# A change to a kernel

A Trainium2 kernel in Tile. Each change is traced through the code before it is run; then its result is given, and at the end why.

## The inputs

The reference program's inputs, by name, type and shape:

~~~text
x: float32 [4, 512, 256]
ctx_1024: float32 [4, 1024, 256]
mask_1x1xSxS2_ik0: int32 [1, 1, 512, 1024]
L0_attn_w_qkv: float32 [256, 3072]
L0_attn_w_o: float32 [1024, 256]
L0_attn_log_p: float32 [16, 1, 1]
L0_attn_log_a: float32 [16, 1, 1]
L0_attn_w1: float32 [32, 32]
L0_attn_b1: float32 [32]
L0_attn_w2: float32 [32, 16]
L0_attn_b2: float32 [16]
L0_xattn_Wq: float32 [256, 256]
L0_xattn_Wk: float32 [256, 256]
L0_xattn_Wv: float32 [256, 256]
L0_xattn_Wo: float32 [256, 256]
L0_xattn_bo: float32 [256]
L0_ffn_Wq: float32 [256, 512]
L0_ffn_Wk: float32 [256, 512]
L0_ffn_Ws: float32 [256, 40]
L0_ffn_Wd: float32 [256, 40]
L0_ffn_Wv: float32 [5, 256, 64]
L0_ffn_Wo: float32 [5, 64, 256]
L1_attn_W_qkv: float32 [768, 256]
L1_attn_W_o: float32 [256, 256]
L1_xattn_w_q: float32 [256, 256]
L1_xattn_b_q: float32 [256]
L1_xattn_w_k: float32 [256, 256]
L1_xattn_b_k: float32 [256]
L1_xattn_w_v: float32 [256, 256]
L1_xattn_b_v: float32 [256]
L1_xattn_w_o: float32 [256, 256]
L1_xattn_b_o: float32 [256]
L1_ffn_gate_w: float32 [32, 256]
L1_ffn_gate_bias: float32 [32]
L1_ffn_w_gate: float32 [32, 128, 256]
L1_ffn_w_up: float32 [32, 128, 256]
L1_ffn_w_down: float32 [32, 256, 128]
L1_ffn_sh_gate: float32 [256, 256]
L1_ffn_sh_up: float32 [256, 256]
L1_ffn_sh_down: float32 [256, 256]
~~~

## The kernel

This version passes the check below. Parts that the changes do not touch are left out, as marked.

~~~python
from contextlib import ExitStack
import numpy as np
import concourse.bass as bass
import concourse.tile as tile
from concourse import mybir
from concourse.masks import make_identity
F32 = mybir.dt.float32
BF16 = mybir.dt.bfloat16
I32 = mybir.dt.int32
AF = mybir.ActivationFunctionType
ALU = mybir.AluOpType
AX = mybir.AxisListType
PSUM = bass.MemoryType.PSUM
P = 128
B, S, D = 4, 512, 256
NT = B * S // P
TB = S // P
SC = 1024
H = 16
FH, FE, FD = 8, 5, 64
E, NX = 32, 34
# ... lines 22 to 26 left out
def t_(pool, shape, dtype, tag, bufs=None):
    return pool.tile(list(shape), dtype, name=tag, tag=tag, bufs=bufs)
def layernorm_T(k, work, b, xnT):
    nc = k.nc
    mv = t_(work, [P, TB, 2], F32, "ln_mv", 2)
    for i in range(TB):
        st = t_(work, [P, 6], F32, "ln_st", 2)
        nc.vector.bn_stats(out=st, in_=k.x[:, b * TB + i, :])
        nc.vector.bn_aggr(out=mv[:, i, :], in_=st)
    rstd = t_(work, [P, TB], F32, "ln_rstd", 2)
    nc.vector.tensor_scalar(rstd, mv[:, :, 1], EPS, None, ALU.add)
    nc.gpsimd.tensor_tensor(rstd, rstd, k.mhalf[:, 0:TB], ALU.pow)
    for i in range(TB):
        xn = t_(work, [P, D], F32, "ln_xn", 2)
        nc.vector.tensor_scalar(
            xn, k.x[:, b * TB + i, :], mv[:, i, 0:1], rstd[:, i : i + 1], ALU.subtract, ALU.mult
        )
        tp = k.ps()
        for c in range(2):
            nc.tensor.transpose(tp[:, c * P : (c + 1) * P], xn[:, c * P : (c + 1) * P], k.ident)
        nc.scalar.copy(
            xnT[:, :, i * P : (i + 1) * P], tp[:, 0:256].rearrange("p (c t) -> p c t", c=2)
        )
def proj(k, out, lhsT, rhs, start=True, stop=True):
    for c in range(2):
        k.nc.tensor.matmul(
            out, lhsT=lhsT(c), rhs=rhs(c), start=start and c == 0, stop=stop and c == 1
        )
def add_to_x(k, tok, y):
    k.nc.vector.tensor_tensor(k.x[:, tok, :], k.x[:, tok, :], y, ALU.add)
def l0_attn(k, a):
    nc = k.nc
    with ExitStack() as ctx:
        wp = ctx.enter_context(k.tc.tile_pool(name="a0_w", bufs=1))
        work = ctx.enter_context(k.tc.tile_pool(name="a0_work", bufs=1))
        dp = ctx.enter_context(k.tc.tile_pool(name="a0_dram", bufs=1, space=bass.MemoryType.DRAM))
        hpp = ctx.enter_context(k.tc.tile_pool(name="a0_hp", bufs=1, space=PSUM))
        ring = ctx.enter_context(k.tc.tile_pool(name="a0_ring", bufs=6, space=PSUM))
        k.ps = lambda: t_(ring, [P, 512], F32, "ps")
        wv = load(k, wp, a, "l0a_wv", eng=nc.scalar)
        cs = load(k, wp, a, "l0a_cs")
        w1s, w1k, w2, b1, pab = (load(k, wp, a, "l0a_" + n) for n in ("w1s", "w1k", "w2", "b1", "pab"))
        wo = load(k, wp, a, "l0a_wo", eng=nc.scalar)
        sp = t_(wp, [P, 2], F32, "sp")
        nc.vector.tensor_scalar(sp, pab[:, 0:2], -1.0, None, ALU.mult)
        sq = t_(wp, [P, 2], F32, "sq")
        nc.vector.tensor_tensor(sq, sp, pab[:, 0:2], ALU.min)
# ... lines 74 to 80 stand in the diff
        kerm = t_(wp, [P, S], F32, "kerm")
        nc.vector.tensor_scalar(kerm, ker, pab[:, 2:3], None, ALU.add)
# ... lines 83 to 92 stand in the diff
        def turned(b, side, g):
            w = t_(work, [P, 2, 2, P], F32, "wqk", 3)
            nc.sync.dma_start(out=w, in_=a["l0a_wqk"][:, side, g])
            xnT = xnTs[b]
            tc_ = t_(work, [P, 2, S], F32, "rope_c", 1)
            ts_ = t_(work, [P, 2, S], F32, "rope_s", 1)
            for half in range(2):
                ps = k.ps()
                proj(k, ps, lambda c: w[:, half, c, :], lambda c: xnT[:, c, :])
                nc.vector.tensor_tensor(tc_[:, half], ps, cs[:, 0, :], ALU.mult)
                nc.vector.tensor_tensor(ts_[:, half], ps, cs[:, 1, :], ALU.mult)
            nc.gpsimd.tensor_tensor(qk[:, side, 0, g, :], tc_[:, 0], ts_[:, 1], ALU.subtract)
            nc.gpsimd.tensor_tensor(qk[:, side, 1, g, :], tc_[:, 1], ts_[:, 0], ALU.add)
        def values(b, i, n):
            ps = k.ps()
            proj(
                k, ps, lambda c: xnTs[b][:, c, i * P : (i + 1) * P],
                lambda c: wv[:, c, n * 512 : (n + 1) * 512],
            )
            nc.scalar.copy(v[:, i, n * 512 : (n + 1) * 512], ps)
        def scores(b, ib, g0, ng):
            n = (ib + 1) * P
            if g0 == 0:
                scr[b, ib] = t_(dp, [P, H, n], F32, f"scr{ib}", 2)
            ps = [k.ps() for _ in range(4)]
            for g in range(ng):
                for half in range(2):
                    for r in range(4):
                        rows = slice(r * 32, r * 32 + 32)
                        nc.tensor.matmul(
                            ps[r][:, g * n : (g + 1) * n],
                            lhsT=qk[rows, 0, half, g0 + g, ib * P : (ib + 1) * P],
                            rhs=qk[rows, 1, half, g0 + g, :n],
                            start=half == 0, stop=half == 1, tile_position=(r * 32, 0),
                        )
            heads = scr[b, ib].rearrange("i (g r) j -> i r g j", r=4)
            for r in range(4):
                sc = t_(work, [P, 512], F32, "sc", 6)
                if r % 2:
                    nc.vector.tensor_scalar(sc[:, : ng * n], ps[r][:, : ng * n], 0.125, None, ALU.mult)
                else:
                    nc.scalar.mul(sc[:, : ng * n], ps[r][:, : ng * n], 0.125)
                nc.sync.dma_start(
                    out=heads[:, r, g0 : g0 + ng, :],
                    in_=sc[:, : ng * n].rearrange("i (g j) -> i g j", g=ng),
                )
        def fetch(b, ib):
            n = (ib + 1) * P
            of = scr.pop((b, ib)).rearrange("(q g i) h j -> q (i h) g j", q=4, g=4)
            sts[b, ib] = []
            for q in range(4):
                st = t_(work, [P, 4, S - P + P * (ib % 2)], F32, f"st{ib % 2}", 4)
                nc.sync.dma_start(out=st[:, :, :n], in_=of[q])
                sts[b, ib].append(st)
        def hidden(b, ib, g):
            n = ib * P + 8 * g + 8
            s = sts[b, ib][g // 4][:, g % 4, :]
# ... lines 150 to 168 stand in the diff
                    rp[half * 64 : half * 64 + 64, :n], lhsT=w2, rhs=hd[:, half, :n],
                    start=True, stop=True,
                )
            nc.vector.tensor_tensor(s[:, :n], rp[:, :n], s[:, :n], ALU.add)
            if g % 8 == 0:
                shifts[b, ib, g // 8] = t_(work, [P, 8], F32, "nmax", 3)
            nc.vector.tensor_reduce(
                shifts[b, ib, g // 8][:, g % 8 : g % 8 + 1], s[:, :n], AX.X, ALU.max, negate=True
            )
        def softmax(b, ib, half):
            shift = shifts.pop((b, ib, half))
            den = t_(work, [P, 8], F32, "den", 2)
            for j in range(8):
                g = half * 8 + j
                n = ib * P + 8 * g + 8
                s = sts[b, ib][g // 4][:, g % 4, :]
                nc.scalar.activation(
                    s[:, :n], s[:, :n], AF.Exp, bias=shift[:, j : j + 1], accum_out=den[:, j : j + 1]
                )
                if g < 15:
                    nc.gpsimd.memset(s[:, n : (ib + 1) * P], 0.0)
            nc.vector.reciprocal(den, den)
            for j in range(8):
# ... lines 192 to 224 stand in the diff
                nc.scalar.copy(oT, op)
            else:
                nc.vector.tensor_tensor(oT, op, oT, ALU.add)
        def rows(b, ib):
            oT = oTs.pop((b, ib))
            sts.pop((b, ib))
# ... lines 231 to 237 stand in the diff
            out = [(1.5, lambda: norm(b))]
            return out + [(3.6, lambda s=s, g=g: turned(b, s, g)) for g in range(4) for s in range(2)]
        def value_list(b):
            return [(1.8, lambda i=i, n=n: values(b, i, n)) for i in range(TB) for n in range(2)]
        def score_list(b, ib):
            ng = (4, 2, 1, 1)[ib]
# ... lines 244 to 299 stand in the diff
    nh, nkb = nk // 512, nk // P
    n, ng = nkb, 4 * B
    ahead = n + 2
    batch, mx, pts, avs, uns, tps, oTs = {}, {}, {}, {}, {}, {}, {}
    def scores(g, s):
        b, c = divmod(g, 4)
        qT, kT, _ = batch[b]
        qb, kh = divmod(s, nh)
        if s == 0:
            mx[g] = t_(work, [P, TB, nh, 4], F32, "mx", 3)
        w = (qb + 1) * P if causal else 512
        ps = [k.ps() for _ in range(4)]
        for h in range(4):
            nc.tensor.matmul(
                ps[h][:, :w],
                lhsT=qT[h * 32 : h * 32 + 32, c, qb * P : (qb + 1) * P],
                rhs=kT[h * 32 : h * 32 + 32, c, kh * 512 : kh * 512 + w],
                start=True, stop=not causal, tile_position=(h * 32, 0),
# ... lines 318 to 323 left out
        for h in range(4):
            to = mx[g][:, qb, kh, h : h + 1]
            if mask_q is None:
                nc.vector.tensor_reduce(to, ps[h][:, :w], AX.X, ALU.max)
            else:
                junk = t_(work, [P, 512], BF16, "junk", 2)
                nc.vector.tensor_tensor_reduce(
                    out=junk, in0=ps[h], in1=mask_q[:, qb, kh * 512 : kh * 512 + 512],
                    scale=1.0, scalar=-3.0e38, op0=ALU.add, op1=ALU.max, accum_out=to,
                )
    def fold(g):
        b, c = divmod(g, 4)
        qT = batch[b][0]
        m = mx.pop(g)
# ... lines 338 to 344 left out
        tp = k.ps()
# ... lines 346 to 350 left out
    def attend(g, kb):
        b, c = divmod(g, 4)
        qT, kT, _ = batch[b]
# ... lines 354 to 356 left out
        ps = [k.ps() for _ in range(4)]
# ... lines 358 to 364 left out
        for h in range(0 if plain else 4):
            if causal:
                to, m = ps[h][:, 0:P], k.behind
            else:
                to, m = ps[h], mask_kT[:, kb, :]
            nc.tensor.matmul(to, lhsT=k.identb, rhs=m, start=False, stop=True)
        pT = t_(work, [P, 4, 512], F32, "pT", 3)
        for h in range(4):
            nc.scalar.activation(pT[:, h, :w], ps[h][:, :w], AF.Exp)
        pts[g, kb] = pT
    def output(g, kb):
        b, c = divmod(g, 4)
        v = batch[b][2]
        q0 = kb * P if causal else 0
        pT = pts.pop((g, kb))
        if kb == 0:
            avs[g] = t_(k.avp, [P, 512], F32, "av")
        for h in range(4):
            nc.tensor.matmul(
                avs[g][h * 32 : h * 32 + 32, q0:],
                lhsT=v[:, kb, (c * 4 + h) * 32 : (c * 4 + h) * 32 + 32],
                rhs=pT[:, h, : S - q0], start=kb == 0, stop=kb == nkb - 1,
                tile_position=(0, h * 32),
            )
        if kb == nkb - 1:
            uns[g] = t_(work, [P, 512], F32, "un", 2)
            nc.scalar.copy(uns[g], avs.pop(g))
    def divide(g):
        un = uns.pop(g)
        tp = k.ps()
        for qb in range(TB):
            nc.tensor.transpose(tp[:, qb * P : (qb + 1) * P], un[:, qb * P : (qb + 1) * P], k.ident)
        tp = tp.rearrange("p (x e) -> p x e", e=32)
        rec = t_(work, [P, 16, 1], F32, "rec", 2)
        nc.vector.reciprocal(rec, tp[:, :, 16:17])
        on = t_(work, [P, 16, 32], F32, "on", 2)
        nc.vector.tensor_tensor(on, tp, rec.to_broadcast([P, 16, 32]), ALU.mult)
        tps[g] = on
    def turn(g):
        b, c = divmod(g, 4)
        on = tps.pop(g)
        tp = k.ps()
        for qb in range(TB):
            nc.tensor.transpose(
                tp[:, qb * P : (qb + 1) * P],
                on[:, qb * 4 : qb * 4 + 4, :].rearrange("p h e -> p (h e)"), k.ident,
            )
        if c == 0:
            oTs[b] = t_(work, [P, 4, S], F32, "oT", 2)
        nc.scalar.copy(oTs[b][:, c, :], tp)
    def rows(b):
        oT = oTs.pop(b)
        for i in range(TB):
            y_rows(b, i, oT[:, :, i * P : (i + 1) * P])
    todo = {}
    def at(t, f, *x):
        todo.setdefault(t, []).append((f, x))
    def begin(b):
        qT, kT, v, units = prep(b)
        batch[b] = qT, kT, v
        return units
    with k.tc.manual_schedule(engines={mybir.EngineType.PE}):
        for u in begin(0):
            u()
        for g in range(ng):
            at(g * n - 1, fold, g)
            at((g + 1) * n + 1, divide, g)
            at((g + 1) * n + 2, turn, g)
            if g % 4 == 3:
                at((g + 1) * n + 3, rows, g // 4)
        for b in range(1, B):
            t0, t1 = (b - 1) * 4 * n + 1, b * 4 * n - ahead
            def spread(b=b, t0=t0, t1=t1):
                units = begin(b)
                for i, u in enumerate(units):
                    at(t0 + i * (t1 - t0) // len(units), u)
            at(t0 - 1, spread)
        for t in range(-ahead, ng * n + 4):
            if 0 <= t < ng * n:
                attend(*divmod(t, n))
            for f, x in todo.pop(t, ()):
                f(*x)
            if t + ahead < ng * n:
                scores(*divmod(t + ahead, n))
            if 1 <= t <= ng * n:
                output(*divmod(t - 1, n))
def pools16(k, ctx, name):
    wp = ctx.enter_context(k.tc.tile_pool(name=name + "_w", bufs=1))
    work = ctx.enter_context(k.tc.tile_pool(name=name + "_work", bufs=1))
# ... lines 454 to 466 stand in the diff
        ve = v.rearrange("p b (h e) -> p (b h) e", e=32)
        k.nc.gpsimd.memset(ve[:, :, 17:32], 0.0)
        k.nc.gpsimd.memset(ve[:, :, 16:17], 1.0)
        out.append(v)
    return out
def heads_of(v, e):
    return v.rearrange("p a (h e) -> p a h e", e=e)
def pools(k, ctx, name):
    wp = ctx.enter_context(k.tc.tile_pool(name=name + "_w", bufs=1))
    work = ctx.enter_context(k.tc.tile_pool(name=name + "_work", bufs=1))
    k.big = ctx.enter_context(k.tc.tile_pool(name=name + "_big", bufs=3, space=PSUM))
    k.small = ctx.enter_context(k.tc.tile_pool(name=name + "_small", bufs=2, space=PSUM))
    k.ps = lambda: t_(k.small, [P, 512], F32, "small")
    return wp, work
def load(k, wp, a, name, dtype=F32, eng=None):
    w = t_(wp, a[name].shape, dtype, name)
    (eng or k.nc.sync).dma_start(out=w, in_=a[name])
    return w
def xattn(k, a, pre, masked):
    nc = k.nc
    with ExitStack() as ctx:
        wp, work = pools16(k, ctx, pre)
        wq, wk, wv, wo, bqk = (
            load(k, wp, a, pre + n) for n in ("wq", "wk", "wv", "wo", "bqk")
        )
        bv = load(k, wp, a, pre + "bv") if masked else None
        vs = padded_v(k, wp, SC // P)
# ... lines 494 to 499 left out
        def prep(b):
            cT = t_(work, [P, 2, SC], F32, "cT", 1)
            nc.sync.dma_start(out=cT, in_=a["ctxT"][:, b])
            xnT = t_(work, [P, 2, S], F32, "xnT", 2)
            kT = t_(work, [P, 4, SC], F32, "kT", 2)
            v = vs[b % 2]
            qT = t_(work, [P, 4, S], F32, "qT", 2)
# ... lines 507 to 515 left out
            def values(kb):
                ps = k.ps()
                for j in range(2):
                    proj(
                        k, ps[:, j * D : (j + 1) * D],
                        lambda i: cT[:, i, (kb + j) * P : (kb + j + 1) * P], lambda i: wv[:, i, :],
                    )
                to = heads_of(v[:, kb : kb + 2, :], 32)[:, :, :, 0:16]
                of = heads_of(ps.rearrange("p (a c) -> p a c", a=2), 16)
                if masked:
                    for j in range(2):
                        nc.vector.tensor_tensor(
                            to[:, j], of[:, j], bv.rearrange("p (h e) -> p h e", e=16), ALU.add
                        )
                else:
                    nc.vector.tensor_copy(to, of)
# ... lines 532 to 537 left out
            units = [lambda: layernorm_T(k, work, b, xnT)]
# ... lines 539 to 547 left out
        heads16(k, work, prep, SC, y_rows, mask_q=mask_q, mask_kT=mask_kT)
def masks(k, wp, work, a, scale):
# ... lines 550 to 567 left out
    ps = k.ps()
    for i in range(SC // P):
        nc.tensor.matmul(ps, lhsT=ones, rhs=mask_kT[:, i, :], start=i == 0, stop=i == SC // P - 1)
    nc.vector.tensor_scalar(scale, ps, SC - 0.5, 0.25, ALU.is_lt, ALU.mult)
    big = t_(work, [P, 1, S], F32, "un", 2)
# ... lines 573 to 579 left out
def l1_attn(k, a):
    nc = k.nc
    with ExitStack() as ctx:
        wp, work = pools16(k, ctx, "l1a")
        wqk, wv, wo, tab, one16 = (
# ... lines 585 to 587 left out
        def prep(b):
            xnT = t_(work, [P, 2, S], F32, "xnT", 2)
            qk = [t_(work, [P, 4, S], F32, n, 2) for n in ("qT", "kT")]
            v = vs[b % 2]
            def turned(side, c):
# ... lines 593 to 602 left out
                else:
                    nc.vector.scalar_tensor_tensor(
                        qk[1][:, c, :], t[:, 0], one16[:, 0:1], t[:, 1], ALU.add, ALU.add
                    )
            def values(i):
                ps = k.ps()
                for j in range(2):
                    proj(
                        k, ps[:, j * D : (j + 1) * D],
                        lambda c: xnT[:, c, (i + j) * P : (i + j + 1) * P], lambda c: wv[:, c, :],
                    )
                nc.scalar.copy(
                    heads_of(v[:, i : i + 2, :], 32)[:, :, :, 0:16],
                    heads_of(ps.rearrange("p (a c) -> p a c", a=2), 16),
                )
            units = [lambda: layernorm_T(k, work, b, xnT)]
            units += [lambda c=c, s=s: turned(s, c) for c in range(4) for s in range(2)]
            units += [lambda i=i: values(i) for i in range(0, TB, 2)]
            return qk[0], qk[1], v, units
        def y_rows(b, i, oT):
            y = k.ps()
            for c in range(4):
                nc.tensor.matmul(y[:, :D], lhsT=oT[:, c, :], rhs=wo[:, c, :], start=c == 0, stop=c == 3)
            add_to_x(k, b * TB + i, y[:, :D])
        heads16(k, work, prep, S, y_rows, causal=True)
def top2(k, work, g):
    nc = k.nc
    n = g.shape[1]
    shape = [P, n, FE, FE]
    this, other = g.unsqueeze(3).to_broadcast(shape), g.unsqueeze(2).to_broadcast(shape)
    beats = t_(work, shape, F32, "beats", 2)
    nc.vector.tensor_tensor(beats, other, this, ALU.is_gt)
    ties = t_(work, shape, F32, "ties", 2)
    nc.vector.tensor_tensor(ties, other, this, ALU.is_equal)
    before = k.before5.rearrange("p (a b) -> p a b", a=FE).unsqueeze(1).to_broadcast(shape)
    nc.gpsimd.tensor_tensor(ties, ties, before, ALU.mult)
    nc.gpsimd.tensor_tensor(beats, beats, ties, ALU.add)
    m = t_(work, [P, n, FE], F32, "top2", 2)
    nc.vector.tensor_reduce(m, beats, AX.X, ALU.add)
    nc.vector.tensor_scalar(m, m, 1.5, None, ALU.is_lt)
    return m
# ... lines 644 to 758 stand in the diff
        wp, work = pools(k, ctx, "l1f")
        dp = ctx.enter_context(k.tc.tile_pool(name="l1f_dram", bufs=1, space=bass.MemoryType.DRAM))
        gw, gb, before8 = (load(k, wp, a, "l1f_" + n) for n in ("gw", "gb", "before8"))
        xnT = t_(wp, [P, B, 2, S], F32, "xnT_all")
        w = []
        for e in range(NX):
            we = t_(wp, [P, 768], F32, f"w{e}")
            (nc.sync, nc.scalar)[e % 2].dma_start(out=we, in_=a["l1f_w"][e])
            w.append(we)
        for b in range(B):
            layernorm_T(k, work, b, xnT[:, b])
        comb = t_(dp, [E, B * S], F32, "comb")
        with k.tc.tile_pool(name="router", bufs=1) as rp:
            router(k, rp, xnT, gw, gb, before8, comb)
        for b in range(B):
            acc = t_(k.big, [P, 2, 512], F32, "big")
            for e in range(NX):
                ps = t_(k.big, [P, 2, 512], F32, "big")
                for n in range(2):
                    proj(
                        k, ps[:, n, :], lambda c: w[e][:, n * 256 + c * P : n * 256 + c * P + P],
                        lambda c: xnT[:, b, c, :],
# ... lines 781 to 784 left out
                nc.vector.tensor_tensor(g, ps[:, 1, :], s, ALU.mult)
                if e < E:
                    cb = t_(work, [P, 512], F32, "cb", 4)
                    nc.sync.dma_start(
                        out=cb, in_=comb[e : e + 1, b * S : (b + 1) * S].to_broadcast([P, S])
                    )
                    nc.gpsimd.tensor_tensor(g, g, cb, ALU.mult)
# ... lines 792 to 798 left out
            for i in range(TB):
                tp = t_(k.small, [P, 512], F32, "small")
# ... lines 801 to 805 left out
def router(k, rp, xnT, gw, gb, before8, comb):
    nc = k.nc
    G = 8
    sc = t_(rp, [P, NT, E], F32, "sc")
    for t in range(NT):
        ps = t_(k.small, [P, 512], F32, "small")
# ... lines 812 to 823 left out
    first = t_(rp, [P, NT * G], F32, "first")
# ... lines 825 to 832 left out
    shape = [P, NT, G, G]
# ... lines 834 to 838 left out
    before = before8.rearrange("p (a b) -> p a b", a=G).unsqueeze(1).to_broadcast(shape)
# ... lines 840 to 845 left out
    rest = t_(rp, [P, NT, E], F32, "rest")
# ... lines 847 to 861 left out
    for b in range(B):
        tp = t_(k.small, [P, 512], F32, "small")
# ... lines 864 to 877 left out
        k.ident = t_(const, [P, P], F32, "ident")
# ... lines 879 to 911 left out
def lay_out(i):
# ... lines 913 to 916 left out
    wqk = w[:, :2048].reshape(D, 2, 4, 4, 2, 32).transpose(0, 1, 4, 2, 3, 5).reshape(D, 2048)
# ... lines 918 to 942 left out
    for pre, (name, bq, bk, bo) in pads.items():
# ... lines 944 to 946 left out
        wo = pad_heads(i[name + "o"]).T.copy()
        wo[16] = bo
# ... lines 949 to 961 left out
    wqk = np.stack([np.stack([pad_heads(both[s, n].T) for n in range(2)], 1) for s in range(2)], 1)
# ... lines 963 to 972 left out
    wqk = np.stack([i["L0_ffn_Wq"], i["L0_ffn_Wk"]], 1)
# ... lines 974 to 976 left out
    wo = np.zeros((384, D), f)
# ... lines 978 to 1009 left out
~~~

## The check

Each version is built for the chip and then run in the instruction-level simulator with its race detector on. The run must end, and the outputs must be finite and agree with the reference within bounds. A version can fail by a data race, a semaphore race, a deadlock, NaN or inf, wrong values, a read of memory that it has not written, or a refusal by the build. The simulator fills memory that was never written with NaN and refuses most reads of bytes that still belong to an earlier tile. Tile gives a tile its slot at its first write; tiles of one tag take their slots in the order in which the code first writes them, while other ready work may be reordered; a deadlock over slots is found when the kernel is built.

## Change 1, to the kernel above

~~~diff
--- before.py
+++ after.py
@@ -74,7 +74,8 @@
         nc.scalar.activation(sq, sq, AF.Exp)
         nc.scalar.activation(sq, sq, AF.Ln, bias=k.one[:, 0:1])
         nc.vector.scalar_tensor_tensor(sp, pab[:, 0:2], 0.0, sq, ALU.max, ALU.add)
-        ker = t_(wp, [P, S], F32, "ker")
+        kerp = ctx.enter_context(k.tc.tile_pool(name="a0_ker", bufs=1))
+        ker = t_(kerp, [P, S], F32, "ker")
         nc.sync.dma_start(out=ker, in_=a["l0a_dist"])
         nc.scalar.activation(ker, ker, AF.Ln, bias=k.one[:, 0:1], scale=sp[:, 1:2])
         nc.vector.tensor_scalar(ker, ker, sp[:, 0:1], -1.0, ALU.mult, ALU.mult)
@@ -83,10 +84,16 @@
         ahead = t_(wp, [P, 8], F32, "ahead")
         nc.sync.dma_start(out=ahead, in_=a["l0a_ahead"])
         nc.vector.tensor_tensor(kerm[:, 504:512], kerm[:, 504:512], ahead, ALU.add)
+        hk = t_(wp, [P, 2, S], F32, "hk")
+        for half in range(2):
+            rows = slice(half * 64, half * 64 + 64)
+            ps = k.ps()
+            nc.tensor.matmul(ps, lhsT=w1k[rows], rhs=ker[rows], start=True, stop=True)
+            nc.scalar.activation(hk[:, half], ps, AF.Identity, bias=b1[:, 0:1])
         qk = t_(wp, [P, 2, 2, 4, S], F32, "qk")
         v = t_(wp, [P, TB, 1024], F32, "v")
         blocks = [(b, ib) for b in range(B) for ib in range(TB)]
-        xnTs, scr, sts, shifts = {}, {}, {}, {}
+        xnTs, scr, sts, shifts, hds = {}, {}, {}, {}, {}
         def norm(b):
             xnTs[b] = t_(work, [P, 2, S], F32, "xnT", 2)
             layernorm_T(k, work, b, xnTs[b])
@@ -150,19 +157,15 @@
             hp = t_(hpp, [P, 2, 512], F32, "hp")
             for half in range(2):
                 rows = slice(half * 64, half * 64 + 64)
-                nc.tensor.matmul(hp[:, half, :n], lhsT=w1s[rows], rhs=s[rows, :n], start=True, stop=False)
-            for half in range(2):
-                rows = slice(half * 64, half * 64 + 64)
-                nc.tensor.matmul(
-                    hp[:, half, :n], lhsT=w1k[rows], rhs=ker[rows, S - n :], start=False, stop=True
-                )
-            hd = t_(work, [P, 2, S], F32, "hd", 2)
-            nc.scalar.activation(hd[:, :, :n], hp[:, :, :n], AF.Gelu, bias=b1[:, 0:1])
+                nc.tensor.matmul(hp[:, half, :n], lhsT=w1s[rows], rhs=s[rows, :n], start=True, stop=True)
+            hd = hds[b, ib, g] = t_(work, [P, 2, S], F32, "hd", 2)
+            nc.vector.tensor_tensor(hd[:, :, :n], hp[:, :, :n], hk[:, :, S - n :], ALU.add)
+            nc.scalar.activation(hd[:, :, :n], hd[:, :, :n], AF.Gelu)
             nc.gpsimd.tensor_tensor(s[:, :n], s[:, :n], kerm[:, S - n :], ALU.add)
-            return hd
-        def refined(b, ib, g, hd):
+        def refined(b, ib, g):
             n = ib * P + 8 * g + 8
             s = sts[b, ib][g // 4][:, g % 4, :]
+            hd = hds.pop((b, ib, g))
             rp = k.ps()
             for half in range(2):
                 nc.tensor.matmul(
@@ -192,33 +195,33 @@
                 g = half * 8 + j
                 n = ib * P + 8 * g + 8
                 s = sts[b, ib][g // 4][:, g % 4, :]
-                nc.vector.tensor_scalar(s[:, :n], s[:, :n], den[:, j : j + 1], None, ALU.mult)
+                nc.gpsimd.tensor_scalar(s[:, :n], s[:, :n], den[:, j : j + 1], None, ALU.mult)
         pjs, oTs = {}, {}
-        def turn(b, ib, jb, q):
-            if q == 0:
-                pjs[b, ib] = t_(work, [P, H, P], F32, "pj", 1)
-            st = sts[b, ib][q]
-            tp = k.ps()
-            for g in range(4):
-                nc.tensor.transpose(
-                    tp[:, g * P : (g + 1) * P], st[:, g, jb * P : (jb + 1) * P], k.ident
-                )
-            to = pjs[b, ib][:, :, q * 32 : q * 32 + 32]
-            of = tp.rearrange("j (i h) -> j h i", h=H)
-            if q % 2:
-                nc.scalar.copy(to, of)
-            else:
-                nc.vector.tensor_copy(to, of)
-        def output(b, ib, jb, hf):
+        def turn(b, ib, hf, jb):
+            pj = pjs[b, ib] = t_(work, [P, H, 64], F32, "pj", 2)
+            for q in range(2):
+                st = sts[b, ib][hf * 2 + q]
+                tp = k.ps()
+                for g in range(4):
+                    nc.tensor.transpose(
+                        tp[:, g * P : (g + 1) * P], st[:, g, jb * P : (jb + 1) * P], k.ident
+                    )
+                to = pj[:, :, q * 32 : q * 32 + 32]
+                of = tp.rearrange("j (i h) -> j h i", h=H)
+                if q:
+                    nc.scalar.copy(to, of)
+                else:
+                    nc.vector.tensor_copy(to, of)
+        def output(b, ib, hf, jb):
             if jb == 0 and hf == 0:
-                oTs[b, ib] = t_(work, [P, 1024], F32, "oT", 1)
-            pj, oT = pjs[b, ib], oTs[b, ib][:, hf * 512 : hf * 512 + 512]
-            op = k.ps()
-            for c in range(4):
+                oTs[b, ib] = t_(work, [P, 8, P], F32, "oT", 2)
+            pj, oT = pjs[b, ib], oTs[b, ib][:, :, hf * 64 : hf * 64 + 64]
+            op = k.ps().rearrange("p (c i) -> p c i", c=8)
+            for c in range(8):
                 for r in range(2):
-                    h = (hf * 4 + c) * 2 + r
+                    h = c * 2 + r
                     nc.tensor.matmul(
-                        op[r * 64 : r * 64 + 64, c * P : (c + 1) * P],
+                        op[r * 64 : r * 64 + 64, c, :],
                         lhsT=v[:, jb, h * 64 : h * 64 + 64], rhs=pj[:, h, :], start=True, stop=True,
                     )
             if jb == 0:
@@ -231,7 +234,7 @@
             y = k.ps()
             for c in range(8):
                 nc.tensor.matmul(
-                    y[:, :D], lhsT=oT[:, c * P : (c + 1) * P], rhs=wo[:, c, :], start=c == 0, stop=c == 7
+                    y[:, :D], lhsT=oT[:, c, :], rhs=wo[:, c, :], start=c == 0, stop=c == 7
                 )
             add_to_x(k, b * TB + ib, y[:, :D])
         def begin_list(b):
@@ -244,56 +247,71 @@
             return [
                 (0.45 * (ib + 1) * ng, lambda g=g: scores(b, ib, g, ng)) for g in range(0, 4, ng)
             ]
-        def output_list(b, ib):
+        def output_list(b, ib, hf):
             out = []
             for jb in range(ib + 1):
-                out += [(0.8, lambda jb=jb, q=q: turn(b, ib, jb, q)) for q in range(4)]
-                out += [(1.0, lambda jb=jb, hf=hf: output(b, ib, jb, hf)) for hf in range(2)]
-            return out + [(3.5, lambda: rows(b, ib))]
+                out += [(1.5, lambda jb=jb: turn(b, ib, hf, jb)), (1.5, lambda jb=jb: output(b, ib, hf, jb))]
+            for i in range(1, len(out) - 1, 2):
+                out[i], out[i + 1] = out[i + 1], out[i]
+            if hf:
+                out.append((3.5, lambda: rows(b, ib)))
+            return out
         with k.tc.manual_schedule(
             engines={mybir.EngineType.PE, mybir.EngineType.Activation}
         ):
             for _, f in begin_list(0) + score_list(0, 0) + score_list(0, 1) + value_list(0):
                 f()
             fetch(0, 0)
-            free, last = [], None
+            first, free, last = [], [], None
             for t, (b, ib) in enumerate(blocks):
                 if t + 2 < len(blocks):
                     nb, ni = blocks[t + 2]
                     if ni == 0:
                         free += begin_list(nb)
                     free += score_list(nb, ni)
-                out = output_list(*blocks[t - 1]) if t else []
-                if ib == 0 and b:
-                    out += value_list(b)
                 fetched = t + 1 == len(blocks)
-                gap = 3.0 + 8 * (0.35 + 0.13 * (ib + 1))
-                total = sum(x for x, _ in out) + max(0.0, sum(x for x, _ in free) - gap)
-                share = [max(0.0, total - 2 * gap) / 12] * 16
-                share[1] = share[9] = gap
-                share[15] = 0.0
-                owed = 0.0
+                gap = 2.6 + 8 * (0.35 + 0.13 * (ib + 1))
+                before, due = None, 0.0
                 for g in range(16):
-                    hd = hidden(b, ib, g)
-                    if g == 0 and last:
+                    hidden(b, ib, g)
+                    if g == 1 and last:
                         softmax(*last, 1)
-                    if g == 8:
+                    if g == 9:
                         softmax(b, ib, 0)
-                    owed += share[g]
-                    while owed > 0.0 and (free or (out and g > 2)):
-                        x, f = out.pop(0) if out and g > 2 else free.pop(0)
+                    if g == 4 and last:
+                        first += output_list(*last, 1)
+                        if ib == 0:
+                            first += value_list(b)
+                    if g == 5:
+                        before = len(first)
+                    if g == 13:
+                        first += output_list(b, ib, 0)
+                    rest = sum(x for x, _ in first + free)
+                    if g < 4 and last:
+                        rest += 3.0 * blocks[t - 1][1] + 6.5 + 14.0 * (ib == 0)
+                    if g < 13:
+                        rest += 3.0 * (ib + 1)
+                    share = max(1.0, (rest - 14.0 - (0, 2, 1)[(g < 4) + (g < 12)] * 7.0) / (16 - g))
+                    due = min(due, 0.0) + (share + 6.0 if g in (3, 11) else share)
+                    while due > 0.0 and (free or first):
+                        x, f = first.pop(0) if first else free.pop(0)
+                        if before:
+                            before -= 1
                         f()
-                        owed -= x
+                        due -= x
                     if g == 12:
-                        while out:
-                            out.pop(0)[1]()
-                    if not out and g > 2 and not fetched:
+                        while before:
+                            first.pop(0)[1]()
+                            before -= 1
+                    if before == 0 and not fetched:
                         fetch(*blocks[t + 1])
                         fetched = True
-                    refined(b, ib, g, hd)
+                    if g:
+                        refined(b, ib, g - 1)
+                refined(b, ib, 15)
                 last = (b, ib)
             softmax(*last, 1)
-            for _, f in output_list(*last):
+            for _, f in first + free + output_list(*last, 1):
                 f()
 def heads16(k, work, prep, nk, y_rows, causal=False, mask_q=None, mask_kT=None):
     nc = k.nc
@@ -454,13 +472,13 @@
     ring = ctx.enter_context(k.tc.tile_pool(name=name + "_ring", bufs=7, space=PSUM))
     k.avp = ctx.enter_context(k.tc.tile_pool(name=name + "_av", bufs=1, space=PSUM))
     k.ps = lambda: t_(ring, [P, 512], F32, "ps")
+    return wp, work
+def padded_v(k, wp, nb):
     k.m4 = []
     for i in range(2):
         m4 = t_(wp, [P, TB, 4, 32], F32, f"m4_{i}")
         k.nc.gpsimd.memset(m4, 0.0)
         k.m4.append(m4)
-    return wp, work
-def padded_v(k, wp, nb):
     out = []
     for i in range(2):
         v = t_(wp, [P, nb, 512], F32, f"v{i}")
@@ -644,115 +662,189 @@
 def l0_ffn(k, a):
     nc = k.nc
     with ExitStack() as ctx:
-        wp, work = pools(k, ctx, "l0f")
+        wp, work = pools16(k, ctx, "l0f")
         wqk, wg, wo = (load(k, wp, a, "l0f_" + n) for n in ("wqk", "wg", "wo"))
         k.before5 = load(k, wp, a, "before5")
-        for b in range(B):
+        batch, prs, dens, pts, avs, uns, os_, zs, zts = ({} for _ in range(9))
+        def prep(b):
             xnT = t_(work, [P, 2, S], F32, "xnT", 2)
-            layernorm_T(k, work, b, xnT)
             qT = t_(work, [P, 4, S], F32, "qT", 2)
             kT = t_(work, [P, 4, S], F32, "kT", 2)
-            for c in range(4):
-                ps = t_(k.big, [P, 2, 512], F32, "big")
-                for side in range(2):
-                    proj(
-                        k, ps[:, side, :], lambda i: wqk[:, i, side, c * P : (c + 1) * P],
-                        lambda i: xnT[:, i, :],
-                    )
-                nc.scalar.mul(qT[:, c, :], ps[:, 0, :], 0.125)
-                nc.vector.tensor_copy(kT[:, c, :], ps[:, 1, :])
             v = t_(work, [P, TB, FH * FD], F32, "v", 2)
-            sel = []
-            for i in range(TB):
-                ps = t_(k.small, [P, 512], F32, "small")
+            lg = t_(work, [P, TB * 16, FE], F32, "lg", 2)
+            xv = t_(work, [P, TB, FE * FD], F32, "xv", 1)
+            sg = t_(work, [P, TB, FH, FE], F32, "sg", 1)
+            sel = t_(work, [P, TB * 16, FE], F32, "sel", 2)
+            batch[b] = qT, kT, v, sel
+            def gates(i):
+                ps = k.ps()
                 proj(
                     k, ps[:, :400], lambda c: xnT[:, c, i * P : (i + 1) * P], lambda c: wg[:, c, :]
                 )
-                gx = t_(work, [P, 400], F32, "gx", 2)
-                nc.scalar.copy(gx, ps[:, :400])
-                m = t_(work, [P, 16, FE], F32, "sel", 6)
-                nc.gpsimd.tensor_copy(m, top2(k, work, gx[:, :80].rearrange("p (h e) -> p h e", e=FE)))
-                sel.append(m)
-                sg = t_(work, [P, FH, FE], F32, "sg", 2)
+                nc.scalar.copy(
+                    lg[:, i * 16 : (i + 1) * 16, :], ps[:, :80].rearrange("p (h e) -> p h e", e=FE)
+                )
+                nc.scalar.copy(xv[:, i, :], ps[:, 80:400])
+            def select():
                 nc.scalar.activation(
-                    sg, gx[:, :40].rearrange("p (h e) -> p h e", e=FE), AF.Sigmoid
-                )
-                nc.gpsimd.tensor_tensor(sg, sg, m[:, :FH], ALU.mult)
-                shape = [P, FH, FD, FE]
-                t = t_(work, shape, F32, "mix", 2)
-                xv = gx[:, 80:].rearrange("p (e d) -> p d e", e=FE)
-                for h in range(FH):
+                    sg.rearrange("p i h e -> p i (h e)"),
+                    lg.rearrange("p (i h) e -> p i (h e)", i=TB)[:, :, :40], AF.Sigmoid,
+                )
+                nc.gpsimd.tensor_copy(sel, top2(k, work, lg))
+                nc.gpsimd.tensor_tensor(
+                    sg.rearrange("p i h e -> p i (h e)"), sg.rearrange("p i h e -> p i (h e)"),
+                    sel.rearrange("p (i h) e -> p i (h e)", i=TB)[:, :, :40], ALU.mult,
+                )
+            def values(i):
+                t = t_(work, [P, FE, FH, FD], F32, "mix", 3)
+                for e in range(FE):
                     nc.gpsimd.tensor_tensor(
-                        t[:, h], xv, sg[:, h : h + 1, :].to_broadcast([P, FD, FE]), ALU.mult
-                    )
-                nc.vector.tensor_reduce(
-                    v[:, i, :].rearrange("p (h d) -> p h d", h=FH), t, AX.X, ALU.add
-                )
-            for i in range(TB):
-                l0_ffn_rows(k, work, b, i, qT, kT, v, sel[i], wo)
-def l0_ffn_rows(k, work, b, i, qT, kT, v, m, wo):
-    nc = k.nc
-    nmax = t_(work, [P, FH], F32, "nmax", 2)
-    den = t_(work, [P, FH], F32, "den", 2)
-    pT = t_(work, [P, FH, TB, P], F32, "pT", 2)
-    for c in range(4):
-        ps = t_(k.big, [P, 2, 512], F32, "big")
-        for r in range(2):
-            rows = slice(r * 64, r * 64 + 64)
-            nc.tensor.matmul(
-                ps[:, r, :], lhsT=qT[rows, c, i * P : (i + 1) * P], rhs=kT[rows, c, :],
-                start=True, stop=True,
+                        t[:, e],
+                        xv[:, i, e * FD : (e + 1) * FD].unsqueeze(1).to_broadcast([P, FH, FD]),
+                        sg[:, i, :, e : e + 1].to_broadcast([P, FH, FD]), ALU.mult,
+                    )
+                nc.gpsimd.tensor_tensor(t[:, 0:2], t[:, 0:2], t[:, 2:4], ALU.add)
+                nc.vector.tensor_tensor(t[:, 0], t[:, 0], t[:, 1], ALU.add)
+                nc.vector.tensor_tensor(
+                    v[:, i, :].rearrange("p (h d) -> p h d", h=FH), t[:, 0], t[:, 4], ALU.add
+                )
+            def gate():
+                for i in range(TB):
+                    gates(i)
+                select()
+                for i in range(TB):
+                    values(i)
+            def heads(c, side):
+                ps = k.ps()
+                proj(k, ps, lambda i: wqk[:, i, side, c * P : (c + 1) * P], lambda i: xnT[:, i, :])
+                if side == 0:
+                    nc.scalar.mul(qT[:, c, :], ps, 0.125)
+                else:
+                    nc.vector.tensor_copy(kT[:, c, :], ps)
+            units = [lambda: layernorm_T(k, work, b, xnT), gate]
+            return units + [lambda c=c, s=s: heads(c, s) for c in range(4) for s in range(2)]
+        def scores(t, c):
+            b, i = divmod(t, TB)
+            qT, kT, _, _ = batch[b]
+            if c == 0:
+                dens[t] = t_(work, [P, FH], F32, "den", 3)
+            nmax = t_(work, [P, 2], F32, "nmax", 4)
+            ps = [k.ps() for _ in range(2)]
+            for r in range(2):
+                rows = slice(r * 64, r * 64 + 64)
+                nc.tensor.matmul(
+                    ps[r], lhsT=qT[rows, c, i * P : (i + 1) * P], rhs=kT[rows, c, :],
+                    start=True, stop=True,
+                )
+            prs[t, c] = t_(work, [P, 2, 512], F32, "pr", 4)
+            for r in range(2):
+                h = c * 2 + r
+                nc.vector.tensor_reduce(nmax[:, r : r + 1], ps[r], AX.X, ALU.max, negate=True)
+                nc.scalar.activation(
+                    prs[t, c][:, r], ps[r], AF.Exp, bias=nmax[:, r : r + 1],
+                    accum_out=dens[t][:, h : h + 1],
+                )
+        def turn(t, c):
+            pr = prs.pop((t, c))
+            pT = pts[t, c] = t_(work, [P, 2, TB, P], F32, "pT", 3)
+            for r in range(2):
+                tp = k.ps()
+                for j in range(TB):
+                    nc.tensor.transpose(
+                        tp[:, j * P : (j + 1) * P], pr[:, r, j * P : (j + 1) * P], k.ident
+                    )
+                to = pT[:, r].rearrange("p j q -> p (j q)")
+                if r or c % 2:
+                    nc.scalar.copy(to, tp)
+                else:
+                    nc.vector.tensor_copy(to, tp)
+        def output(t, c):
+            b, i = divmod(t, TB)
+            v = batch[b][2]
+            pT = pts.pop((t, c))
+            if c == 0:
+                avs[t] = t_(k.avp, [P, 512], F32, "av")
+            for j in range(TB):
+                for r in range(2):
+                    h = c * 2 + r
+                    nc.tensor.matmul(
+                        avs[t][r * 64 : r * 64 + 64, c * P : (c + 1) * P],
+                        lhsT=v[:, j, h * FD : (h + 1) * FD], rhs=pT[:, r, j, :],
+                        start=j == 0, stop=j == TB - 1, tile_position=(0, r * 64),
+                    )
+            if c == 3:
+                uns[t] = t_(work, [P, 512], F32, "un", 2)
+                nc.scalar.copy(uns[t], avs.pop(t))
+        def divide(t):
+            b, i = divmod(t, TB)
+            m = batch[b][3][:, i * 16 + FH : i * 16 + 16, :]
+            un = uns.pop(t)
+            tp = k.ps()
+            for c in range(4):
+                nc.tensor.transpose(tp[:, c * P : (c + 1) * P], un[:, c * P : (c + 1) * P], k.ident)
+            rec = t_(work, [P, FH, 1], F32, "rec", 2)
+            nc.vector.reciprocal(rec[:, :, 0], dens.pop(t))
+            o = t_(work, [P, FH, FD], F32, "o", 2)
+            nc.vector.tensor_tensor(
+                o, tp.rearrange("p (h d) -> p h d", h=FH), rec.to_broadcast([P, FH, FD]), ALU.mult
             )
-        nc.vector.tensor_reduce(nmax[:, c * 2 : c * 2 + 2], ps, AX.X, ALU.max, negate=True)
-        for r in range(2):
-            h = c * 2 + r
-            pr = t_(work, [P, 512], F32, "pr", 3)
-            nc.scalar.activation(
-                pr, ps[:, r, :], AF.Exp, bias=nmax[:, h : h + 1], accum_out=den[:, h : h + 1]
+            w = t_(work, [P, FE, FH, FD], F32, "mix", 3)
+            for e in range(FE):
+                nc.gpsimd.tensor_tensor(
+                    w[:, e], o, m[:, :, e : e + 1].to_broadcast([P, FH, FD]), ALU.mult
+                )
+            z = zs[t] = t_(work, [P, FE * FD], F32, "z", 2)
+            nc.gpsimd.tensor_tensor(w[:, :, 0:4], w[:, :, 0:4], w[:, :, 4:8], ALU.add)
+            nc.vector.tensor_tensor(w[:, :, 0:2], w[:, :, 0:2], w[:, :, 2:4], ALU.add)
+            nc.vector.tensor_tensor(
+                z.rearrange("p (e d) -> p e d", e=FE), w[:, :, 0], w[:, :, 1], ALU.add
             )
-            tp = t_(k.small, [P, 512], F32, "small")
-            for j in range(TB):
-                nc.tensor.transpose(tp[:, j * P : (j + 1) * P], pr[:, j * P : (j + 1) * P], k.ident)
-            to = pT[:, h].rearrange("p j q -> p (j q)")
-            if r:
-                nc.scalar.copy(to, tp)
-            else:
-                nc.vector.tensor_copy(to, tp)
-    av = t_(k.small, [P, 512], F32, "small")
-    for h in range(FH):
-        for j in range(TB):
-            nc.tensor.matmul(
-                av[:, h * FD : (h + 1) * FD], lhsT=pT[:, h, j, :], rhs=v[:, j, h * FD : (h + 1) * FD],
-                start=j == 0, stop=j == TB - 1,
-            )
-    rec = t_(work, [P, FH, 1], F32, "rec", 2)
-    nc.vector.reciprocal(rec[:, :, 0], den)
-    o = t_(work, [P, FH, FD], F32, "o", 2)
-    nc.vector.tensor_tensor(
-        o, av.rearrange("p (h d) -> p h d", h=FH), rec.to_broadcast([P, FH, FD]), ALU.mult
-    )
-    t = t_(work, [P, FE, FD, FH], F32, "mix", 2)
-    for e in range(FE):
-        nc.gpsimd.tensor_tensor(
-            t[:, e], o.rearrange("p h d -> p d h"),
-            m[:, FH:, e : e + 1].rearrange("p h x -> p x h").to_broadcast([P, FD, FH]), ALU.mult,
-        )
-    z = t_(work, [P, 384], F32, "z", 2)
-    nc.vector.tensor_reduce(
-        z[:, : FE * FD].rearrange("p (e d) -> p e d", e=FE), t, AX.X, ALU.add
-    )
-    tp = t_(k.small, [P, 512], F32, "small")
-    for c in range(3):
-        n = min(P, FE * FD - c * P)
-        nc.tensor.transpose(tp[:n, c * P : (c + 1) * P], z[:, c * P : c * P + n], k.ident)
-    zT = t_(work, [P, 3, P], F32, "zT", 2)
-    nc.scalar.copy(zT[:, 0:2, :], tp[:, :256].rearrange("p (c t) -> p c t", c=2))
-    nc.scalar.copy(zT[:64, 2, :], tp[:64, 256:384])
-    y = t_(k.small, [P, 512], F32, "small")
-    for c in range(3):
-        n = min(P, FE * FD - c * P)
-        nc.tensor.matmul(y[:, :D], lhsT=zT[:n, c, :], rhs=wo[:n, c, :], start=c == 0, stop=c == 2)
-    add_to_x(k, b * TB + i, y[:, :D])
+        def experts(t):
+            z = zs.pop(t)
+            tp = k.ps()
+            for c in range(3):
+                n = min(P, FE * FD - c * P)
+                nc.tensor.transpose(tp[:n, c * P : (c + 1) * P], z[:, c * P : c * P + n], k.ident)
+            zT = zts[t] = t_(work, [P, 3, P], F32, "zT", 2)
+            nc.scalar.copy(zT[:, 0:2, :], tp[:, :256].rearrange("p (c t) -> p c t", c=2))
+            nc.scalar.copy(zT[:64, 2, :], tp[:64, 256:384])
+        def rows(t):
+            zT = zts.pop(t)
+            y = k.ps()
+            for c in range(3):
+                n = min(P, FE * FD - c * P)
+                nc.tensor.matmul(
+                    y[:, :D], lhsT=zT[:n, c, :], rhs=wo[:n, c, :], start=c == 0, stop=c == 2
+                )
+            add_to_x(k, t, y[:, :D])
+        todo = {}
+        def at(s, f, *x):
+            todo.setdefault(s, []).append((f, x))
+        n = NT * 4
+        with k.tc.manual_schedule(engines={mybir.EngineType.PE}):
+            for f in prep(0):
+                f()
+            for t in range(NT):
+                at(t * 4 + 8, divide, t)
+                at(t * 4 + 14, experts, t)
+                at(t * 4 + 16, rows, t)
+            for b in range(1, B):
+                def spread(b=b):
+                    for i, f in enumerate(prep(b)):
+                        at((b - 1) * 16 + 6 + i, f)
+                at((b - 1) * 16 + 5, spread)
+            for s in range(n + 4):
+                if s < n:
+                    scores(*divmod(s, 4))
+                for f, x in todo.pop(s, ()):
+                    f(*x)
+                if 3 <= s < n + 3:
+                    output(*divmod(s - 3, 4))
+                if 2 <= s < n + 2:
+                    turn(*divmod(s - 2, 4))
+            for s in sorted(todo):
+                for f, x in todo[s]:
+                    f(*x)
 def l1_ffn(k, a):
     nc = k.nc
     with ExitStack() as ctx:
~~~

### Trace

1. The hunks in order.
   - Hunk 1: `ker` moves to a new pool `a0_ker`, entered on the same `ctx`.
   - Hunk 2: new `hk` [P,2,512] in `a0_w`, two matmuls through tag `ps`, and dict `hds`.
   - Hunk 3: the `w1k` matmuls leave `hidden`. A DVE add of `hp` and `hk` writes `hd`, which is passed through `hds`.
   - Hunk 4: the `den` multiply moves to GpSimd. `turn`/`output` work on half blocks; `pj` goes from [P,16,128]×1 to [P,16,64]×2, and `oT` from 4 KiB×1 to [P,8,128]×2.
   - Hunk 5: `rows` indexes `oT[:, c, :]`.
   - Hunk 6: `output_list` takes `hf` and swaps entries; the main loop is re-paced, with `refined` one step behind `hidden`.
   - Hunk 7: `m4` moves from `pools16` to `padded_v`.
   - Hunk 8: `l0_ffn` is rewritten on `pools16` (7 ring banks and 1 `av`).

2. Does `ker` free anything by moving? `kerp = ctx.enter_context(...)` closes only with the whole layer, alongside `a0_w` and `a0_work`. So its 2,048 bytes stay held while every other tag is live. The move saves nothing.

3. Is `hk` the right addend? The old term was `w1k` against `ker[rows, S - n :]`, plus bias `b1`. Now `hk[:, half]` holds that product for all 512 columns plus `b1`, and `hk[:, :, S - n :]` takes the same columns. The halves use row groups 0-63 and 64-127 and separate `ps` tiles. The DVE add has one PSUM input (`hp`) and one SBUF input, which the Trainium skill's PSUM page allows. Closed.

4. Is `hd` (2 slots) enough? `hidden(g)` writes slot g, then `refined(g-1)` reads the other. The third write, in `hidden(g+1)`, comes after `refined(g-1)` in code. Closed.
   `softmax(b, ib, 0)` at g = 9 follows `refined(7)` at g = 8, and `softmax(*last, 1)` follows `refined(b, ib, 15)`. The three `nmax` slots suffice. The moved multiply has SBUF operands only, so GpSimd may run it.

5. SBUF growth in `l0_attn`: `hk` adds 4,096, `oT` adds 4,096 and `pj` adds 0 (2×4,096 against 8,192). Growth is 8,192 bytes, so the layer is added up per partition.
   - `a0_w` and `a0_ker`: `wv` (2×1024 fp32) 8,192; `cs` (2×512) 4,096; `wo` (8×256) 8,192; `w1s` and `w1k` (128 columns each) 1,024; `w2` (64 columns) 256; `ker` 2,048; `kerm` 2,048; `hk` 4,096; `qk` (2·2·4·512) 32,768; `v` (4·1024) 16,384. Sum 79,104, small tiles aside.
   - `a0_work`: `ln_xn` 2×1,024 = 2,048; `xnT` 2×4,096 = 8,192; `wqk` 3×2,048 = 6,144; `rope_c` and `rope_s` 8,192; `sc` 6×2,048 = 12,288; `st0` 4×(4·384·4 = 6,144) = 24,576; `st1` 4×8,192 = 32,768; `hd` 2×4,096 = 8,192; `pj` 8,192; `oT` 8,192. Sum 118,784.
   - Outside the layer: `k.x` (16 tokens × 256; its allocation is left out, read here as fp32) 16,384; `k.ident` 512.
   - Total 79,104 + 118,784 + 16,896 = 214,784.

6. Against the limit: the Trainium skill's SBUF page gives 224 KiB active per partition on trn2, less a 16 KiB DMA-descriptor scratch, so about 208 KiB, or about 212,800 bytes. The total is about 2,000 bytes over, before `identb`, `behind`, `mhalf`, the other `ln_*`, `nmax`, `den`, `pab` and `b1` tiles. The old total is 206,592 and fits with about 6 KiB left. Could slots overlap in time? All these tags sit in pools open until `ctx` closes, each with its own `bufs` slots. The suspicion stands: no space for `l0_attn`.

7. The swap in `output_list`, for ib = 1: before it `[t0, o0, t1, o1]`; with i = 1 the list is `[t0, t1, o0, o1]`. `turn` does `pj = pjs[b, ib] = t_(...)`, keyed without `jb`, and `output` reads `pjs[b, ib]` when called. So `o0` runs after `t1` has replaced the entry: it multiplies `v[:, 0]` with the probabilities of block 1, and `o1` uses the same tile. For ib = 3, `t0, t1, o0, t2, o1, t3, o2, o3` gives `o0` block 1, `o1` block 2, `o2` block 3. Only ib = 0 is right. These are finite but wrong attention outputs for three blocks in four, on every schedule.

8. Does the pacing ever call `fetch` before its scores? At t = 2, `free` starts at 32.1 and ends with three `turned` units and `scores(1,0)` left. At t = 3 those three `turned` units go by g = 3. At g = 4 seven output items enter `first`, ahead of `scores(1,0)`. At g = 10 `due` is about -0.273; at g = 11 it is 6.727, which covers two items of 1.5 and `rows` at 3.5, leaving 0.227 > 0, so `scores(1,0)` is popped too. `before` is then 0 and `fetch(1,0)` finds its entry. At t = 4 both `scores(1,1)` units go at g = 3. The margin is narrow, but the order holds, and later batches repeat it.

9. `st` reuse: `fetch` of t+1 writes the tag last used by block t-1. It waits for `before == 0`, which includes `rows` of that block. `values(b)` follow the last outputs of batch b-1 in `first`. Closed.

10. `k.m4` in `padded_v`: `xattn` calls `padded_v` before `heads16`; the `l1_attn` lines that build `vs` are left out. `l0_ffn` never uses `m4`.

11. `l0_ffn`: `scores` takes 2 of 7 `ps`. `turn(t, c)` comes two steps after `scores`, so at most three `pr` tiles of four live; `output` runs one step later, before the next `turn`, within three `pT`. `divide` at 4t+8 follows `output(t,3)` at 4t+6. `gate` holds one `mix` per `values` call. Sums over experts match: `t[:, 0:2] + t[:, 2:4]`, then the two halves, then `t[:, 4]`. GpSimd operands are SBUF only. The large tags come to roughly 198 KiB with `k.x`. No fault found.

12. Weighing: two faults. The space overrun in `l0_attn` is met while the kernel is built, before any value exists. The `pjs` overwrite would give wrong values in the simulator if the build got through. The space total rests on an fp32 `k.x` and on the 16 KiB scratch being reserved, so some doubt remains between the two. The forecast is a refusal for lack of SBUF space, with wrong values behind it.

Verdict before the run: the build refuses it (chance of passing: 3 in 100).

### Result

The version was refused by the build.

~~~text
ValueError: Not enough space for pool "a0_work" with 116.34375 kb per partition, max_allocated=0 in MemoryType.SB. There was 115.09375 kb per partition left
  Pool allocated at kernel.py:61
  line 1098, in kernel: build(nc, arrays)
  line 1092, in build: body(tc, a, out, upto)
  line 965, in body: with ExitStack() as ctx:
~~~

## Trying a fix

Step 6 found it: `a0_work` asks 116.34375 kb with 115.09375 kb left, 1.25 kb short; `oT` at two slots costs 4 KiB. One slot suffices, as `rows` drains by g = 12, before the next `oT` at g = 13. Step 7's `pjs` overwrite needs keys with `hf` and `jb`.

~~~diff
--- before.py
+++ after.py
@@ -199,5 +199,5 @@
         pjs, oTs = {}, {}
         def turn(b, ib, hf, jb):
-            pj = pjs[b, ib] = t_(work, [P, H, 64], F32, "pj", 2)
+            pj = pjs[b, ib, hf, jb] = t_(work, [P, H, 64], F32, "pj", 2)
             for q in range(2):
                 st = sts[b, ib][hf * 2 + q]
@@ -215,6 +215,6 @@
         def output(b, ib, hf, jb):
             if jb == 0 and hf == 0:
-                oTs[b, ib] = t_(work, [P, 8, P], F32, "oT", 2)
-            pj, oT = pjs[b, ib], oTs[b, ib][:, :, hf * 64 : hf * 64 + 64]
+                oTs[b, ib] = t_(work, [P, 8, P], F32, "oT", 1)
+            pj, oT = pjs.pop((b, ib, hf, jb)), oTs[b, ib][:, :, hf * 64 : hf * 64 + 64]
             op = k.ps().rearrange("p (c i) -> p c i", c=8)
             for c in range(8):
~~~

`a0_work` falls to 112.34375 kb, which leaves 2.75 kb; even if the 2 KiB of `a0_ker` still has to fit there, 0.75 kb remains. The swapped order holds two `pj` tiles at most, which matches its two slots. List costs are unchanged, so the pacing of step 8 stands. The remaining risk is the rewritten `l0_ffn`, which the refusal hid; its space total stays below the limit and its slot counts hold. A pass is likely. Chance of passing: 83 in 100.

The patched version passed the check.

The run confirms that the two mends together suffice for the check; it was not run on a chip, and neither mend was tested alone. The patch cures both faults. It gives up the second `oT` slot, so a block's first write of `oT` must wait for the last use in `rows`. In the cause, "`oT` at two slots costs 4 KiB" is the second slot's share. `a0_ker`, held to the end, could still be mended.

## Why change 1 failed

The rule comes from the message, read with the sums of step 5: a pool must fit whole in what remains, every tag without `offset=` at its full number of slots, whether or not those are live together. Before the change, one `oT` slot and no `hk` kept the layer within it.

The second fault's rule is Python's: a dict entry holds its last assignment, and `output` looks it up when called. Before the change, each `output` ran before the next `turn` replaced the entry.

On a chip. The build refuses this version, so no program exists and nothing reaches a chip.

The trace in hindsight. Step 6 decided it, from the sums in step 5; its 118,784 bytes for the large `a0_work` tags is the message's 119,136 less 352 bytes of small tiles. Its overrun of about 2,000 bytes counts `ker` and leaves out small tiles, so it is not the 1,280 bytes of the message, which measures one pool against what was left.

The refusal settles its doubt whether the layer fits. It rested on left-out lines for `k.x`, and step 10 on those that build `vs`. Step 7's second fault follows from the code, but no run showed it: the build refused the version that had it, and the patched version keys by `hf` and `jb`. Step 8's pacing figures recount as written, and the patched version leaves those costs alone.

To carry over. When a change adds a resident tile or a second slot to a layer near the SBUF limit, total every tag times its `bufs` in bytes, small padded tiles included, and credit a move to another pool only if that pool is not open beside the tight one or the bytes share a slot. When it reorders producers and consumers, check that the key between them names every tile live at once.
